# Reordering of the row-sum, weighted-context, bias and second-layer preparation steps across the PE, ACT, DVE and GpSimd streams, with new PSUM bank placement

A Trainium2 kernel in raw Bass, reviewed for correctness before it was run.

## The reference

~~~python
import numpy as np
import jax
import jax.numpy as jnp
def _softmax(x, axis=-1):
    return jax.nn.softmax(x, axis=axis)
def _gelu(x):
    return jax.nn.gelu(x, approximate=True)
def _silu(x):
    return jax.nn.silu(x)
def _sigmoid(x):
    return jax.nn.sigmoid(x)
def _layernorm(x, axis=-1, eps=1e-05):
    m = jnp.mean(x, axis=axis, keepdims=True)
    v = jnp.var(x, axis=axis, keepdims=True)
    return (x - m) / jnp.sqrt(v + eps)
def _scatter_add(tgt, idx, src, axis=0):
    return tgt.at[idx].add(src)
def _segment_sum(src, seg, n):
    return jax.ops.segment_sum(src, seg, n)
kernel_name = 'mk_xattn_seq_d2_seqx_r2_f2312b'
def setup_inputs(seed: int=0):
    np.random.seed(seed)
    _w = jnp.asarray
    def _rec_inputs():
        import jax
        import jax.numpy as jnp
        _rk = jax.random.key(seed)
        x = -0.000125 + 0.9999 * jax.random.normal(jax.random.fold_in(_rk, 1), (32, 256, 512), jnp.float32)
        _lenS = 256 - jax.random.randint(jax.random.fold_in(_rk, 7), (32,), 0, max(1, 256 // 4) + 1, jnp.int32)
        _lenS2 = 256 - jax.random.randint(jax.random.fold_in(_rk, 8), (32,), 0, max(1, 256 // 4) + 1, jnp.int32)
        _ctx_512P = jax.random.normal(jax.random.fold_in(_rk, 11), (32, 16, 256), jnp.float32)
        _ctx_512c = jax.random.dirichlet(jax.random.fold_in(_rk, 511), 0.3 * jnp.ones((16,), jnp.float32), (32, 256))
        _ctx_512t = jnp.einsum('bsk,bkd->bsd', _ctx_512c, _ctx_512P)
        _ctx_512t = _ctx_512t * jax.lax.rsqrt(jnp.mean(jnp.square(_ctx_512t)) + 1e-12) * 0.953939
        ctx_512 = 0.000227908 + 0.99994 * (_ctx_512t + 0.3 * jax.random.normal(jax.random.fold_in(_rk, 611), (32, 256, 256), jnp.float32))
        return (x, ctx_512)
    x, ctx_512 = _rec_inputs()
    def _L0_xattn_setup():
        import jax, jax.numpy as jnp
        import numpy as np
        B, T, E = (8, 2048, 512)
        M, L = (128, 256)
        EPS = 1e-06
        key = jax.random.key(seed)
        ks = jax.random.split(key, 5)
        return {'emb': jax.random.normal(ks[0], (B, T, E), dtype=jnp.float32), 'latent': jax.random.normal(ks[1], (B, M, L), dtype=jnp.float32), 'Wq': jax.random.normal(ks[2], (E, E), dtype=jnp.float32) * (1.0 / np.sqrt(E)), 'bq': jnp.zeros((E,), dtype=jnp.float32), 'Wk': jax.random.normal(ks[3], (L, E), dtype=jnp.float32) * (1.0 / np.sqrt(L)), 'bk': jnp.zeros((E,), dtype=jnp.float32), 'Wv': jax.random.normal(ks[4], (L, E), dtype=jnp.float32) * (1.0 / np.sqrt(L)), 'bv': jnp.zeros((E,), dtype=jnp.float32), 'gamma': jnp.ones((E,), dtype=jnp.float32), 'beta': jnp.zeros((E,), dtype=jnp.float32)}
    _L0_xattn_all = _L0_xattn_setup()
    _L0_xattn_in = {k: v for k, v in _L0_xattn_all.items() if k in ('Wq', 'bq', 'Wk', 'bk', 'Wv', 'bv', 'gamma', 'beta')}
    del _L0_xattn_all
    def _L1_xattn_setup():
        import jax, jax.numpy as jnp
        import numpy as np
        QUERY_DIM = 512
        KEY_DIM = 256
        HIDDEN_DIM = 512
        B, LQ, LK = (8, 1024, 1024)
        key = jax.random.key(seed)
        ks = jax.random.split(key, 10)
        s_q = 1.0 / np.sqrt(QUERY_DIM)
        s_k = 1.0 / np.sqrt(KEY_DIM)
        s_h = 1.0 / np.sqrt(HIDDEN_DIM)
        return {'query': jax.random.normal(ks[0], (B, LQ, QUERY_DIM), jnp.float32), 'key': jax.random.normal(ks[1], (B, LK, KEY_DIM), jnp.float32), 'Wq': jax.random.uniform(ks[2], (QUERY_DIM, HIDDEN_DIM), jnp.float32, -s_q, s_q), 'bq': jax.random.uniform(ks[3], (HIDDEN_DIM,), jnp.float32, -s_q, s_q), 'Wk': jax.random.uniform(ks[4], (KEY_DIM, HIDDEN_DIM), jnp.float32, -s_k, s_k), 'bk': jax.random.uniform(ks[5], (HIDDEN_DIM,), jnp.float32, -s_k, s_k), 'Wv': jax.random.uniform(ks[6], (KEY_DIM, HIDDEN_DIM), jnp.float32, -s_k, s_k), 'bv': jax.random.uniform(ks[7], (HIDDEN_DIM,), jnp.float32, -s_k, s_k), 'Wo': jax.random.uniform(ks[8], (HIDDEN_DIM, QUERY_DIM), jnp.float32, -s_h, s_h), 'bo': jax.random.uniform(ks[9], (QUERY_DIM,), jnp.float32, -s_h, s_h)}
    _L1_xattn_all = _L1_xattn_setup()
    _L1_xattn_in = {k: v for k, v in _L1_xattn_all.items() if k in ('Wq', 'bq', 'Wk', 'bk', 'Wv', 'bv', 'Wo', 'bo')}
    del _L1_xattn_all
    return {'x': x, 'ctx_512': ctx_512, 'L0_xattn_Wq': _L0_xattn_in['Wq'], 'L0_xattn_bq': _L0_xattn_in['bq'], 'L0_xattn_Wk': _L0_xattn_in['Wk'], 'L0_xattn_bk': _L0_xattn_in['bk'], 'L0_xattn_Wv': _L0_xattn_in['Wv'], 'L0_xattn_bv': _L0_xattn_in['bv'], 'L0_xattn_gamma': _L0_xattn_in['gamma'], 'L0_xattn_beta': _L0_xattn_in['beta'], 'L1_xattn_Wq': _L1_xattn_in['Wq'], 'L1_xattn_bq': _L1_xattn_in['bq'], 'L1_xattn_Wk': _L1_xattn_in['Wk'], 'L1_xattn_bk': _L1_xattn_in['bk'], 'L1_xattn_Wv': _L1_xattn_in['Wv'], 'L1_xattn_bv': _L1_xattn_in['bv'], 'L1_xattn_Wo': _L1_xattn_in['Wo'], 'L1_xattn_bo': _L1_xattn_in['bo']}
def reference(x, ctx_512, L0_xattn_Wq, L0_xattn_bq, L0_xattn_Wk, L0_xattn_bk, L0_xattn_Wv, L0_xattn_bv, L0_xattn_gamma, L0_xattn_beta, L1_xattn_Wq, L1_xattn_bq, L1_xattn_Wk, L1_xattn_bk, L1_xattn_Wv, L1_xattn_bv, L1_xattn_Wo, L1_xattn_bo):
    import jax
    import jax.numpy as jnp
    def _L0_xattn_ref(emb, latent, Wq, bq, Wk, bk, Wv, bv, gamma, beta):
        import jax, jax.numpy as jnp
        import numpy as np
        B, T, E = (8, 2048, 512)
        M, L = (128, 256)
        EPS = 1e-06
        q = jnp.einsum('bte,ef->btf', emb, Wq) + bq
        k = jnp.einsum('bml,le->bme', latent, Wk) + bk
        v = jnp.einsum('bml,le->bme', latent, Wv) + bv
        scale = 1.0 / jnp.sqrt(jnp.asarray(E, dtype=q.dtype))
        w = jnp.einsum('bte,bme->btm', q, k) * scale
        w = jax.nn.softmax(w, axis=1)
        pred = jnp.einsum('btm,bme->bte', w, v)
        x = pred + emb
        mu = jnp.mean(x, axis=-1, keepdims=True)
        var = jnp.var(x, axis=-1, keepdims=True)
        return (x - mu) * jax.lax.rsqrt(var + EPS) * gamma + beta
    def _L1_xattn_ref(query, key, Wq, bq, Wk, bk, Wv, bv, Wo, bo):
        import jax, jax.numpy as jnp
        import numpy as np
        QUERY_DIM = 512
        KEY_DIM = 256
        HIDDEN_DIM = 512
        B, LQ, LK = (8, 1024, 1024)
        scale = HIDDEN_DIM ** (-0.5)
        Q = jnp.einsum('bqd,dh->bqh', query, Wq) + bq
        K = jnp.einsum('bkd,dh->bkh', key, Wk) + bk
        V = jnp.einsum('bkd,dh->bkh', key, Wv) + bv
        scores = jnp.einsum('bqh,bkh->bqk', Q, K) * scale
        weights = jax.nn.softmax(scores, axis=-1)
        attended = jnp.einsum('bqk,bkh->bqh', weights, V)
        out = jnp.einsum('bqh,hd->bqd', attended, Wo) + bo
        return query + out
    x = _L0_xattn_ref(x, ctx_512, L0_xattn_Wq, L0_xattn_bq, L0_xattn_Wk, L0_xattn_bk, L0_xattn_Wv, L0_xattn_bv, L0_xattn_gamma, L0_xattn_beta)
    x = _L1_xattn_ref(x, ctx_512, L1_xattn_Wq, L1_xattn_bq, L1_xattn_Wk, L1_xattn_bk, L1_xattn_Wv, L1_xattn_bv, L1_xattn_Wo, L1_xattn_bo)
    return x
_drawn_inputs = setup_inputs
def setup_inputs(seed=0):
    import zlib
    import numpy as np
    out = dict(_drawn_inputs(seed))
    spreads = {'L0_xattn_bq': (0.0, 0.8),
     'L0_xattn_bk': (0.0, 0.1),
     'L0_xattn_bv': (0.0, 0.1),
     'L0_xattn_gamma': (1.0, 0.2),
     'L0_xattn_beta': (0.0, 0.1)}
    factors = {'L1_xattn_Wq': 2.779,
     'L1_xattn_bq': 8.0,
     'L1_xattn_Wk': 2.768,
     'L1_xattn_bk': 8.0,
     'L1_xattn_bv': 3.01}
    for name, (base, spread) in spreads.items():
        noise = np.random.default_rng([zlib.crc32(name.encode()), seed]).standard_normal(out[name].shape)
        drawn = base * np.exp(spread * noise) if base else spread * noise
        out[name] = jnp.asarray(drawn.astype(out[name].dtype))
    for name, factor in factors.items():
        out[name] = (out[name] * factor).astype(out[name].dtype)
    return out
~~~

## The kernel before

This version passed the check below.

Parts that the change does not touch are left out, as marked.

~~~python
from contextlib import ExitStack
import concourse.bass as bass
from concourse import mybir
F32 = mybir.dt.float32
F32R = mybir.dt.float32r
ALU = mybir.AluOpType
ACT = mybir.ActivationFunctionType
AX_X = mybir.AxisListType.X
P = 128
BANKS = 8
LOWEST = -3.4028235e38
EPS = 1e-6
FRONT = {"xT", "cT", "rb", "y", "s0", "rs", "wc", "pr"}
def tiles(name, n):
    return [(name, k) for k in range(n)]
STEADY = (tiles("xT", 4) + tiles("cT", 2) + tiles("y", 2) + tiles("nT", 4) + tiles("rb", 1) + tiles("s0", 2)
          + tiles("y1", 2) + tiles("wc", 2) + tiles("rs", 1) + tiles("s1", 2) + tiles("pr", 2) + tiles("pt", 2)
          + [("pr", 2), ("pc", 0), ("pr", 3), ("pc", 1)] + tiles("out", 4))
PREP0 = tiles("wqT0", 4) + tiles("wkT0", 2) + tiles("wqk0", 2) + tiles("u0", 1)
PREP1A = tiles("wqT1", 4) + tiles("wkT1", 2)
PREP1B = tiles("wvT1", 2) + tiles("wqk1", 2) + tiles("q1", 1) + tiles("u1", 1)
PREP1C = tiles("wvo", 2) + tiles("bo1", 1)
PREP_BANKS = (7, 0, 1, 2, 3, 4, 5, 6, 7) + (0, 1, 2, 3, 4, 5) + (6, 7, 2, 3, 4, 5) + (6, 7, 3)
def place_banks():
    bank, turn = {}, 0
    for t in STEADY:
        if t[0] in ("rb", "rs"):
            bank[t] = (turn + 3) % BANKS
        else:
            bank[t] = turn % BANKS
            turn += 1
    bank.update(zip(PREP0 + PREP1A + PREP1B + PREP1C, PREP_BANKS))
    return bank
BANK = place_banks()
def front_only(order):
    return [t for t in order if t[0] in FRONT]
def insert_after(order, tile, extra):
    at = order.index(tile) + 1
    return order[:at] + extra + order[at:]
FIRST = insert_after(insert_after(insert_after(front_only(STEADY), ("y", 1), PREP1A), ("s0", 1), PREP1B),
                     ("pr", 3), PREP1C)
FIRST = PREP0 + FIRST
LAST = [t for t in STEADY if t[0] not in FRONT]
class Iteration:
    def __init__(self, pairs, known, j=None):
# ... lines 46 to 48 left out
        self.parity = known % 2
    def times(self, per, plus):
        return self.known * per + plus if self.j is None else self.j * (2 * per) + (self.known * per + plus)
    def loads(self):
        n = 16 * (self.known // 2 + 1)
        return n if self.j is None else self.j * 16 + n
    def fill(self, tile):
        b = BANK[tile]
        def upto(order, end):
            return sum(1 for t in order[:end] if BANK[t] == b)
        if self.j is None and self.known == 0:
            return upto(FIRST, FIRST.index(tile) + 1)
        order = LAST if self.j is None and self.known == self.pairs else STEADY
        steady = upto(STEADY, len(STEADY))
        return self.times(steady, upto(FIRST, len(FIRST)) - steady + upto(order, order.index(tile) + 1))
def two_cross_attentions(nc, x, ctx, wq0, bq0, wk0, bk0, wv0, bv0, gamma, beta,
                         wq1, bq1, wk1, bk1, wv1, bv1, wo1, bo1, out):
    S, T, D = x.shape
    M, C = ctx.shape[1:]
    PAIRS = S // 2
    KD, KC = D // P, C // P
    J = 2 * T // P
    RT, RM = T // P, M // P
    SCALE = float(D) ** -0.5
# ... lines 73 to 76 left out
    with ExitStack() as whole:
        def sb(name, shape, dt=F32, scope=whole):
            return scope.enter_context(nc.sbuf_tensor(name, shape, dt))
        def pair(name, shape, scope=whole):
            return sb(name + "_hi", shape, F32R, scope), sb(name + "_lo", shape, F32R, scope)
        def sem(name):
            return whole.enter_context(nc.semaphore(name))
        psum = [whole.enter_context(nc.psum_tensor(f"bank{b}", [P, 512], F32)) for b in range(BANKS)]
        ident = sb("ident", [P, P])
        ones_r = sb("ones_r", [P, P], F32R)
        WQK = [pair("wqk0", [P, KD, C]), pair("wqk1", [P, KD, C])]
        WV0 = pair("wv0", [P, KC, D])
        WVO = pair("wvo", [P, KC, D])
        terms = [sb("terms0", [P, KD + KC + 1]), sb("terms1", [P, KD + KC + 1])]
        ccol = [t[:, KD:KD + KC + 1] for t in terms]
        u_b = [sb("u0_b", [P, D]), sb("u1_b", [P, D])]
        bv0_b = sb("bv0_b", [P, D])
        gamma_b = sb("gamma_b", [P, D])
# ... lines 95 to 97 left out
        XN = [sb("x_even", [P, J, D]), sb("x_odd", [P, J, D])]
        ctxn = sb("ctxn", [P, J, C])
        XT = pair("xT", [P, KD, J * P])
        Y = pair("y", [P, KC, J * P])
        E0 = sb("e0", [P, 2, RM, T])
        N = sb("n", [P, J, D])
        diag = sb("diag", [P, J * P])
        rs = sb("rs", [P, J])
        prod = [sb("prod0", [P, D]), sb("prod1", [P, D])]
        r0 = sb("r0", [P, J])
        r0s = sb("r0s", [P, J])
        RB = sb("rb", [P, J * P])
# ... lines 110 to 125 left out
        W = pair("w", [P, 2, RM, T])
        WC = pair("wc", [P, 2, KC, T])
        CT, CN = [CT_even, CT_odd], [CN_even, CN_odd]
        with ExitStack() as stage1:
# ... lines 130 to 133 left out
            wv1_sb = sb("wv1_sb", [P, KC, D], scope=stage1)
            wvT1 = sb("wvT1", [P, KD, C], scope=stage1)
            wo1_sb = sb("wo1_sb", [P, KD, D], scope=stage1)
            bo1_b = sb("bo1_b", [P, D], scope=stage1)
# ... lines 138 to 143 left out
        NT = pair("nT", [P, KD, J * P])
        Y1 = pair("y1", [P, KC, J * P])
        PT = pair("pt", [P, 2, RM, T])
        PC = pair("pc", [P, 2, KC, T])
        E1 = sb("e1", [P, 2, RT, M])
        R = sb("r", [P, J, D])
        filled = [sem(f"filled{b}") for b in range(BANKS)]
        emptied = [sem(f"emptied{b}") for b in range(BANKS)]
        x_loaded = [sem("x_even_loaded"), sem("x_odd_loaded")]
        ctx_loaded = sem("ctx_loaded")
        ROWS = 4
# ... lines 155 to 189 left out
        def _(sp):
# ... lines 191 to 205 left out
            sp.dma_start(wv0_sb[:], wv0.rearrange("(k p) e -> p k e", p=P)).then_inc(loaded["wv0"], 16)
            for t, v in ((bv0_b, bv0), (gamma_b, gamma), (beta_b, beta), (bo1_b, bo1)):
                sp.dma_start(t[:], v.partition_broadcast(P)).then_inc(rows_in_or_stored, 16)
            sp.dma_start(wq1_sb[:], wq1.rearrange("(k p) e -> p k e", p=P)).then_inc(loaded["wq1"], 16)
            for t, v in ((bq1_b, bq1), (bk1_b, bk1)):
                sp.dma_start(t[:], v.partition_broadcast(P)).then_inc(loaded["rows1"], 16)
            with nc.allow_non_contiguous_dma("two vectors, one element per partition"):
                for t, v in ((gamma_col, gamma), (bv1_col, bv1)):
                    sp.dma_start(t[:], by_partition(v)).then_inc(loaded["cols"], 16)
# ... lines 215 to 242 left out
        def _(pe):
# ... lines 244 to 252 left out
            def product(dst, terms, last=True, first=True):
                for n, (w, m) in enumerate(terms):
                    mm = pe.matmul(dst, w, m, start=first and n == 0, stop=last and n == len(terms) - 1)
                return mm
            def transposes(it, name, k, blocks):
                dst = begin(it, name, k)
                for n, src in enumerate(blocks):
                    mm = pe.transpose(dst[:, n * P:(n + 1) * P], src, ident[:])
                end(mm, name, k)
# ... lines 262 to 292 left out
                            end(mm, "wqT0", e)
                transpose_kv(it, "wkT0", wk0_sb, loaded["wk0"])
                weight_products(it, 0, wqT0, wkT0)
                pe.wait_ge(u_ready, 1)
                spread(it, "u0", terms[0])
            def prepare1a(it):
                pe.wait_ge(loaded["wq1"], 16)
                for e in range(KD):
                    transposes(it, "wqT1", e, [wq1_sb[:, k, e * P:(e + 1) * P] for k in range(KD)])
                transpose_kv(it, "wkT1", wk1_sb, loaded["wk1"])
            def prepare1b(it):
                transpose_kv(it, "wvT1", wv1_sb, loaded["wv1"])
                weight_products(it, 1, wqT1, wkT1)
                pe.wait_ge(dots_ready, (KD + KC + 1) + KD)
                spread(it, "q1", betaq)
                pe.wait_ge(u_ready, 2)
                spread(it, "u1", terms[1])
            def prepare1c(it):
                for g in range(2):
                    wait_emptied(pe, it, "wvT1", g)
                pe.wait_ge(loaded["wo1"], 16)
                pe.wait_ge(loaded["cols"], 16 * 2)
                for c in range(KC):
                    dst = begin(it, "wvo", c)
                    end(product(dst[:, :D], [(wvT1[:, h, c * P:(c + 1) * P], wo1_sb[:, h, :])
                                             for h in range(KD)]), "wvo", c)
                dst = begin(it, "bo1")
                end(product(dst[:, :D], [(bv1_col[:, h:h + 1].to_broadcast([P, P]), wo1_sb[:, h, :])
                                         for h in range(KD)]), "bo1")
            def transpose_inputs(it):
                xn = XN[it.parity]
                pe.wait_ge(x_loaded[it.parity], it.loads())
                for k in range(KD):
# ... lines 326 to 343 left out
            def spread_r0(it):
                pe.wait_ge(r0s_ready, it.times(1, 1))
                spread(it, "rb", r0s)
            def scores0(it):
                ct = CT[it.parity]
# ... lines 349 to 352 left out
                for b in range(2):
                    dst = begin(it, "s0", b)
                    for mt in range(RM):
                        m0 = b * M + mt * P
                        part = dst[:, mt * T:(mt + 1) * T]
# ... lines 358 to 363 left out
            def scores1(it):
                ct = CT[1 - it.parity]
                for c in range(KC):
                    wait_emptied(pe, it, "y1", c)
                for b in range(2):
                    dst = begin(it, "s1", b)
                    for tt in range(RT):
                        t0 = b * T + tt * P
                        terms = []
                        for c in range(KC):
                            terms += passes([h[:, c, t0:t0 + P] for h in Y1],
                                            [h[:, c, b * M:(b + 1) * M] for h in ct])
                        mm = product(dst[:, tt * M:(tt + 1) * M], terms)
                    end(mm, "s1", b)
            def weigh(it, name, b, cn, probs):
                dst = begin(it, name, b)
                for ct in range(KC):
                    terms = []
                    for mt in range(RM):
                        terms += passes([h[:, b * RM + mt, ct * P:(ct + 1) * P] for h in cn],
                                        [h[:, b, mt, :] for h in probs])
                    mm = product(dst[:, ct * T:(ct + 1) * T], terms)
                end(mm, name, b)
            def weigh0(it, b):
                pe.wait_ge(w_lo, it.times(2 * RM, (b + 1) * RM))
                if b == 0:
                    pe.wait_ge(cn_lo, it.times(1, 1))
                weigh(it, "wc", b, CN[it.parity], W)
            def row_sums(it):
                dst = begin(it, "rs")
                end(product(dst[:], [(ones_r[:], h[:, :, mt, :]) for mt in range(RM) for h in W]), "rs")
            def transpose_probs(it, b):
                wait_emptied(pe, it, "s1", b)
                transposes(it, "pt", b, [E1[:, b, tt, mt * P:(mt + 1) * P] for mt in range(RM) for tt in range(RT)])
            def apply(it, name, source, j, left, right):
                b, tt = divmod(j, RT)
                if tt == 0:
                    wait_emptied(pe, it, source, b)
                dst = begin(it, name, j)
                terms = []
                for ct in range(KC):
                    terms += passes([h[:, b, ct, tt * P:(tt + 1) * P] for h in left], [h[:, ct, :] for h in right])
                end(product(dst[:], terms), name, j)
            def iteration(it):
                begin_it = it.j is None and it.known == 0
                if begin_it:
                    prepare0(it)
                if it.front:
                    transpose_inputs(it)
                    project(it, "y", "xT", WQK[0], XT)
                if begin_it:
                    prepare1a(it)
                if it.back:
                    transpose_n(it)
                if it.front:
                    spread_r0(it)
                    scores0(it)
                if begin_it:
                    prepare1b(it)
                if it.back:
                    project(it, "y1", "nT", WQK[1], NT)
                if it.front:
                    weigh0(it, 0)
                    weigh0(it, 1)
                    row_sums(it)
                if it.back:
                    scores1(it)
                if it.front:
                    if begin_it:
                        pe.wait_ge(wv0_ready, 1)
                    apply(it, "pr", "wc", 0, WC, WV0)
                    apply(it, "pr", "wc", 1, WC, WV0)
                if it.back:
                    transpose_probs(it, 0)
                    transpose_probs(it, 1)
                for b in range(2):
                    if it.front:
                        apply(it, "pr", "wc", 2 + b, WC, WV0)
                    if it.back:
                        wait_emptied(pe, it, "pt", b)
                        weigh(it, "pc", b, CN[1 - it.parity], PT)
                if begin_it:
                    prepare1c(it)
                if it.back:
                    for j in range(J):
# ... lines 449 to 453 left out
        def _(act):
            def round_bank(it, name, k, dst, bias=None, scale=None):
                wait_filled(act, it, name, k)
                if bias is not None:
                    i = act.activation(dst, at((name, k))[:], ACT.Identity, bias=bias)
                elif scale is not None:
                    i = act.activation(dst, at((name, k))[:], ACT.Copy, scale=scale)
                else:
                    i = act.activation(dst, at((name, k))[:], ACT.Copy)
                i.then_inc(hi[name] if name in hi else prep_hi, 1)
            def prep_copy(it, name, k, dst, scale=1.0):
                wait_filled(act, it, name, k)
                src = at((name, k))[:, 0:dst.free_size()] if len(dst.shape) == 2 else at((name, k))[:]
                act.activation(dst, src, ACT.Copy, scale=scale).then_inc(emptied[BANK[name, k]], 1)
            def two(t, g):
# ... lines 469 to 474 left out
            def prepare0(it):
                for e in (0, 2):
                    prep_copy(it, "wqT0", e, wqT0[:, e, :])
                prep_copy(it, "wkT0", 0, two(wkT0, 0))
                for k in range(KD):
                    round_weights(it, 0, k, SCALE)
                prep_copy(it, "u0", 0, u_b[0][:])
            def prepare1a(it):
                for e in range(KD):
                    prep_copy(it, "wqT1", e, wqT1[:, e, :])
                for g in range(2):
                    prep_copy(it, "wkT1", g, two(wkT1, g))
            def prepare1b(it):
                for g in range(2):
                    prep_copy(it, "wvT1", g, two(wvT1, g))
                act.wait_ge(gscale_ready, 1)
                for k in range(KD):
                    round_weights(it, 1, k, gscale[:, k:k + 1])
                prep_copy(it, "u1", 0, u_b[1][:])
            def cut_v0(it):
                act.wait_ge(loaded["wv0"], 16)
                act.activation(WV0[0][:], wv0_sb[:], ACT.Copy).then_inc(wv0_hi, 1)
            def prepare1c(it):
                for c in range(KC):
                    round_bank(it, "wvo", c, WVO[0][:, c, :])
            def softmax0(it):
                for b in range(2):
                    act.wait_ge(neg0_ready, it.times(2, b + 1))
                    for mt in range(RM):
                        q = b * RM + mt
                        e = act.activation(E0[:, b, mt, :], E0[:, b, mt, :], ACT.Exp,
                                           bias=neg0[:, q:q + 1], accum_out=sum0[:, q:q + 1])
                    e.then_inc(exp0_ready, 1)
                for b in range(2):
                    act.wait_ge(rinv0_ready, it.times(2, b + 1))
                    for mt in range(RM):
                        q = b * RM + mt
                        act.activation(W[0][:, b, mt, :], E0[:, b, mt, :], ACT.Copy,
                                       scale=rinv0[:, q:q + 1]).then_inc(hi["w"], 1)
            def softmax1(it):
                for b in range(2):
                    act.wait_ge(neg1_ready, it.times(2, b - 1))
                    for tt in range(RT):
                        q = b * RT + tt
                        e = act.activation(E1[:, b, tt, :], at(("s1", b))[:, tt * M:(tt + 1) * M], ACT.Exp,
                                           bias=neg1[:, q:q + 1], accum_out=sum1[:, q:q + 1])
                    e.then_inc(emptied[BANK["s1", b]], 1)
            def biases(it, blocks):
                if blocks[0] == 0:
                    wait_emptied(act, it, "rs")
                for j in blocks:
                    if j >= 2:
                        act.wait_ge(x_biased, it.times(J, j - 1))
                    act.activation(prod[j % 2][:], bv0_b[:], ACT.Copy, scale=rs[:, j:j + 1]).then_inc(bias_ready, 1)
            def row_terms(it, blocks):
                for j in blocks:
                    act.wait_ge(prod_ready, it.times(J, j + 1 - J))
                    act.activation(prod[j % 2][:], prod[j % 2][:], ACT.Copy,
                                   accum_out=r1[:, j:j + 1]).then_inc(r1_ready, 1)
            def halves(t, b):
                return t[:, b].rearrange("p k t -> p (k t)")
            def iteration(it):
                begin_it = it.j is None and it.known == 0
                if begin_it:
                    prepare0(it)
                if it.front:
                    for k in range(KD):
                        round_bank(it, "xT", k, XT[0][:, k, :])
                    for c in range(KC):
                        round_bank(it, "cT", c, CT[it.parity][0][:, c, :])
                    act.wait_ge(ctx_loaded, it.times(16, 16))
                    act.activation(CN[it.parity][0][:], ctxn[:], ACT.Copy).then_inc(hi["cn"], 1)
                    if begin_it:
                        cut_v0(it)
                    for c in range(KC):
                        round_bank(it, "y", c, Y[0][:, c, :], bias=ccol[0][:, c:c + 1])
                if begin_it:
                    prepare1a(it)
                if it.back:
                    for k in range(KD):
                        round_bank(it, "nT", k, NT[0][:, k, :])
                if it.front:
                    prep_copy(it, "rb", 0, RB[:])
                if it.back:
                    row_terms(it, (0, 1))
                if it.front:
                    softmax0(it)
                if begin_it:
                    prepare1b(it)
                if it.back:
                    row_terms(it, (2, 3))
                    for c in range(KC):
                        round_bank(it, "y1", c, Y1[0][:, c, :], bias=ccol[1][:, c:c + 1])
                if it.front:
                    for b in range(2):
                        round_bank(it, "wc", b, halves(WC[0], b))
                    if begin_it:
                        act.wait_ge(rows_in_or_stored, 16 * ROWS)
                    biases(it, (0, 1))
                if begin_it:
                    prepare1c(it)
                if it.back:
                    softmax1(it)
                if it.front:
                    biases(it, (2, 3))
                if it.back:
                    for b in range(2):
                        round_bank(it, "pt", b, halves(PT[0], b))
                    for b in range(2):
                        round_bank(it, "pc", b, halves(PC[0], b))
            run(act, iteration)
        @block.vector
        def _(dve):
            rounded = {"prep": 0, "dots": 0}
            def low(it, name, k, dst, high, bias=None, scale=None, per=0, back=0):
                dve.wait_ge(hi[name], it.times(per, k + 1 - back * per))
                src = at((name, k))[:]
                if bias is not None:
                    i = dve.scalar_tensor_tensor(dst, src, bias, high.bitcast(F32), ALU.add, ALU.subtract)
                else:
                    i = dve.tensor_tensor(dst, src, high.bitcast(F32), ALU.subtract)
                i.then_inc(emptied[BANK[name, k]], 1)
# ... lines 597 to 602 left out
            def low_wqk(it, L, scale_of):
                for g in range(KD // 2):
                    bank = at((f"wqk{L}", g))
                    low_weights(it, f"wqk{L}", g, [[h[:, 2 * g + n, :] for h in WQK[L]] for n in range(2)],
                                [bank[:, n * C:(n + 1) * C] for n in range(2)],
                                [scale_of(2 * g + n) for n in range(2)])
            def dot(dst, a, b):
# ... lines 610 to 661 left out
            def prepare1b(it):
                low_wqk(it, 1, lambda k: gscale[:, k:k + 1])
                wait_filled(dve, it, "q1")
                dve.tensor_tensor(bq1_b[:], at(("q1", 0))[:], bq1_b[:], ALU.add).then_inc(emptied[BANK["q1", 0]], 1)
            def column_terms1(it):
                wait_emptied(dve, it, "q1")
                dve.wait_ge(loaded["wk1"], 16)
                wk_bq(1, wk1_sb, bq1_b, bk1_b)
            def prepare1c(it):
                for c in range(KC):
                    low_weights(it, "wvo", c, [[h[:, c, :] for h in WVO]], [at(("wvo", c))[:]], [1.0])
                wait_filled(dve, it, "bo1")
                dve.wait_ge(rows_in_or_stored, 16 * ROWS)
                dve.tensor_tensor(bo1_b[:], at(("bo1", 0))[:, 0:D], bo1_b[:], ALU.add)\
                   .then_inc(emptied[BANK["bo1", 0]], 1)
                wait_emptied(dve, it, "bo1")
                dve.tensor_tensor(beta_b[:], beta_b[:], bo1_b[:], ALU.add).then_inc(beta_ready, 1)
            def row_terms0(it):
# ... lines 680 to 682 left out
                for j in range(J):
                    if it.j is not None or it.known or j:
                        dve.wait_ge(r0_ready, it.times(J, j))
                    dve.tensor_tensor_reduce(RB[:], XN[it.parity][:, j, :], u_b[0][:], 1.0, 0.0, ALU.mult,
                                             ALU.add, r0[:, j:j + 1]).then_inc(r0_ready, 1)
                dve.wait_ge(r0_ready, it.times(J, J))
                dve.tensor_scalar(r0s[:], r0[:], ccol[0][:, KC:KC + 1], None, ALU.add).then_inc(r0s_ready, 1)
            def maxima0(it):
                for b in range(2):
                    if b == 0:
                        wait_emptied(dve, it, "rb")
                    wait_filled(dve, it, "s0", b)
                    dve.memset(waited[:, b:b + 1], 0.0)
                    for mt in range(RM):
                        q = b * RM + mt
                        i = dve.tensor_tensor_reduce(E0[:, b, mt, :], at(("s0", b))[:, mt * T:(mt + 1) * T],
                                                     RB[:, b * T:(b + 1) * T], 1.0, LOWEST, ALU.add, ALU.max,
                                                     mx0[:, q:q + 1])
                        i.then_inc(*((emptied[BANK["s0", b]], 1) if mt == RM - 1 else (mx0_ready, 1)))
                    dve.wait_ge(mx0_ready, it.times(2, b + 1))
                    wait_emptied(dve, it, "s0", b)
                    q = slice(b * RM, (b + 1) * RM)
                    dve.tensor_scalar(neg0[:, q], mx0[:, q], -1.0, None, ALU.mult).then_inc(neg0_ready, 1)
            def maxima1(it):
                s = ccol[1][:, KC:KC + 1]
                dve.wait_ge(r1_ready, it.times(J, 0))
                for b in range(2):
                    wait_filled(dve, it, "s1", b)
                    q = slice(b * RT, (b + 1) * RT)
                    dve.tensor_reduce(mx1[:, q], at(("s1", b))[:].rearrange("p (t m) -> p t m", t=RT), AX_X,
                                      ALU.max).then_inc(mx1_ready, 1)
                    dve.wait_ge(mx1_ready, it.times(2, b - 1))
# ... lines 715 to 719 left out
            def normalise0(it):
                for b in range(2):
                    dve.wait_ge(exp0_ready, it.times(2, b + 1))
                    q = slice(b * RM, (b + 1) * RM)
                    dve.reciprocal(rinv0[:, q], sum0[:, q]).then_inc(rinv0_ready, 1)
                for b in range(2):
                    for mt in range(RM):
                        q = b * RM + mt
                        dve.wait_ge(hi["w"], it.times(2 * RM, q + 1))
                        dve.scalar_tensor_tensor(W[1][:, b, mt, :], E0[:, b, mt, :], rinv0[:, q:q + 1],
                                                 W[0][:, b, mt, :].bitcast(F32), ALU.mult, ALU.subtract)\
                           .then_inc(w_lo, 1)
            def norm_and_output(it):
                xn = XN[it.parity]
                def add(j):
                    wait_filled(dve, it, "pr", j)
                    dve.wait_ge(x_biased, it.times(J, j + 1))
                    dve.tensor_tensor(xn[:, j, :], at(("pr", j))[:], xn[:, j, :], ALU.add)\
                       .then_inc(emptied[BANK["pr", j]], 1)
                def statistics(j):
                    wait_emptied(dve, it, "pr", j)
                    dve.bn_stats(stats[:, j, :], xn[:, j, :]).then_inc(stats_ready, 1)
                def aggregate(b):
# ... lines 743 to 756 left out
                def cut_pc(b):
                    low(it, "pc", b, halves(PC[1], b), halves(PC[0], b), per=2, back=1)
                def cut_pt(b):
                    low(it, "pt", b, halves(PT[1], b), halves(PT[0], b), per=2, back=1)
                if it.front:
                    add(0)
# ... lines 763 to 765 left out
                if it.back:
                    cut_pt(0)
                    cut_pt(1)
                    wait_emptied(dve, it, "s1", 1)
                    dve.reciprocal(rinv1[:], sum1[:]).then_inc(rinv1_ready, 1)
                if it.front:
# ... lines 772 to 801 left out
                if it.back:
                    output(3)
            def halves(t, b):
                return t[:, b].rearrange("p k t -> p (k t)")
            def iteration(it):
                begin_it = it.j is None and it.known == 0
                if begin_it:
                    prepare0(it)
                if it.front:
                    for k in range(KD):
                        low(it, "xT", k, XT[1][:, k, :], XT[0][:, k, :], per=KD)
                    for c in range(KC):
                        low(it, "cT", c, CT[it.parity][1][:, c, :], CT[it.parity][0][:, c, :], per=KC)
                    row_terms0(it)
                    for c in range(KC):
                        low(it, "y", c, Y[1][:, c, :], Y[0][:, c, :], bias=ccol[0][:, c:c + 1], per=KC)
                if begin_it:
                    prepare1a(it)
                    cut_v0(it)
                if it.back:
                    for k in range(KD):
                        low(it, "nT", k, NT[1][:, k, :], NT[0][:, k, :], per=KD, back=1)
                if it.front:
                    maxima0(it)
                if begin_it:
                    beta_wq1(it)
                if it.front:
                    normalise0(it)
                if begin_it:
                    row_terms1(it)
                    prepare1b(it)
                if it.back:
                    for c in range(KC):
                        low(it, "y1", c, Y1[1][:, c, :], Y1[0][:, c, :], bias=ccol[1][:, c:c + 1], per=KC, back=1)
                if it.front:
                    for b in range(2):
                        low(it, "wc", b, halves(WC[1], b), halves(WC[0], b), per=2)
                    wait_filled(dve, it, "rs")
                    for j in range(J):
                        q = slice(j * P, (j + 1) * P)
                        i = dve.tensor_tensor_reduce(diag[:, q], at(("rs", 0))[:, q], ident[:], 1.0, 0.0, ALU.mult,
                                                     ALU.add, rs[:, j:j + 1])
                    i.then_inc(emptied[BANK["rs", 0]], 1)
                if begin_it:
                    column_terms1(it)
                if it.back:
                    maxima1(it)
                norm_and_output(it)
                if begin_it:
                    prepare1c(it)
            run(dve, iteration)
        @block.gpsimd
        def _(pool):
            pool.memset(ones_r[:].bitcast(F32), 1.0).then_inc(consts_ready, 1)
            pool.memset(ident[:], 0.0).then_inc(ident_ready, 1)
            pool.wait_ge(ident_ready, 1)
            pool.affine_select(out=ident[:], in_=ident[:], compare_op=ALU.not_equal, fill=1.0, base=0,
                               pattern=[[-1, P]], channel_multiplier=1).then_inc(ident_ready, 1)
            pool.memset(minus_half[:], -0.5).then_inc(consts_ready, 1)
            pool.wait_ge(consts_ready, 2)
            def cut_ctx(it):
                pool.wait_ge(hi["cn"], it.times(1, 1))
                pool.tensor_tensor(CN[it.parity][1][:], ctxn[:], CN[it.parity][0][:].bitcast(F32), ALU.subtract)\
                    .then_inc(cn_lo, 1)
            def rstds(it):
                for b in range(2):
                    pool.wait_ge(var_ready, it.times(2, b + 1))
                    q = slice(b * RT, (b + 1) * RT)
                    pool.tensor_tensor(rstd[:, q], var_eps[:, q], minus_half[:, q], ALU.pow).then_inc(rstd_ready, 1)
            def row_products(it):
                for j in range(J):
                    pool.wait_ge(n_ready, it.times(J, j + 1 - J))
                    if j >= 2:
                        pool.wait_ge(r1_ready, it.times(J, j - 1 - J))
                    pool.tensor_tensor(prod[j % 2][:], N[:, j, :], u_b[1][:], ALU.mult).then_inc(prod_ready, 1)
            def add_bias(it):
                xn = XN[it.parity]
                for j in range(J):
                    pool.wait_ge(bias_ready, it.times(J, j + 1))
                    pool.tensor_tensor(xn[:, j, :], prod[j % 2][:], xn[:, j, :], ALU.add).then_inc(x_biased, 1)
            def scale_n(it):
                pool.wait_ge(rows_in_or_stored, it.times(16, 16 * (ROWS - 1)))
                for j in range(J):
                    pool.tensor_tensor(R[:, j, :], N[:, j, :], gamma_b[:], ALU.mult).then_inc(scaled_ready, 1)
            def add_beta(it):
                for j in range(J):
                    pool.wait_ge(scaled_ready, it.times(J, j + 1 - J))
                    pool.tensor_tensor(R[:, j, :], R[:, j, :], beta_b[:], ALU.add).then_inc(resid_ready, 1)
            def iteration(it):
                if it.front:
                    cut_ctx(it)
                if it.back:
                    row_products(it)
                    scale_n(it)
                if it.front:
                    add_bias(it)
                if it.back:
                    add_beta(it)
                if it.front:
                    rstds(it)
            def guarded(it):
                if it.j is None and it.known == 0:
                    iteration(it)
                    wait_emptied(pool, it, "u1")
                    pool.wait_ge(beta_ready, 1)
                else:
                    iteration(it)
            run(pool, guarded)
_INS = ['x', 'ctx_512', 'L0_xattn_Wq', 'L0_xattn_bq', 'L0_xattn_Wk', 'L0_xattn_bk', 'L0_xattn_Wv', 'L0_xattn_bv',
        'L0_xattn_gamma', 'L0_xattn_beta', 'L1_xattn_Wq', 'L1_xattn_bq', 'L1_xattn_Wk', 'L1_xattn_bk',
        'L1_xattn_Wv', 'L1_xattn_bv', 'L1_xattn_Wo', 'L1_xattn_bo']
def kernel(**inputs):
    import numpy as _np
# ... lines 915 to 919 left out
    for name in _INS:
        a = _np.ascontiguousarray(inputs[name])
        arrays[f"in_{name}_dram"] = a
        args.append(nc.dram_tensor(f"in_{name}_dram", a.shape, _mybir.dt.from_np(a.dtype), kind="ExternalInput").ap())
    args.append(nc.dram_tensor("out_0_dram", inputs['x'].shape, _mybir.dt.float32, kind="ExternalOutput").ap())
# ... lines 925 to 928 left out
~~~

## The change

The change forms the softmax row sums before the weighted context, so that the bias products and GpSimd's bias additions start earlier. The spread of the second layer's row vector `u1` leaves the middle of the first pass and joins the last preparation group, with banks reassigned to match. GpSimd's row products and beta additions are split in two, so that the bias additions interleave with the residual work. The arithmetic is meant to stay the same.

~~~diff
--- before.py
+++ after.py
@@ -13,20 +13,20 @@
 FRONT = {"xT", "cT", "rb", "y", "s0", "rs", "wc", "pr"}
 def tiles(name, n):
     return [(name, k) for k in range(n)]
 STEADY = (tiles("xT", 4) + tiles("cT", 2) + tiles("y", 2) + tiles("nT", 4) + tiles("rb", 1) + tiles("s0", 2)
-          + tiles("y1", 2) + tiles("wc", 2) + tiles("rs", 1) + tiles("s1", 2) + tiles("pr", 2) + tiles("pt", 2)
+          + tiles("y1", 2) + tiles("rs", 1) + tiles("wc", 2) + tiles("s1", 2) + tiles("pr", 2) + tiles("pt", 2)
           + [("pr", 2), ("pc", 0), ("pr", 3), ("pc", 1)] + tiles("out", 4))
 PREP0 = tiles("wqT0", 4) + tiles("wkT0", 2) + tiles("wqk0", 2) + tiles("u0", 1)
 PREP1A = tiles("wqT1", 4) + tiles("wkT1", 2)
-PREP1B = tiles("wvT1", 2) + tiles("wqk1", 2) + tiles("q1", 1) + tiles("u1", 1)
-PREP1C = tiles("wvo", 2) + tiles("bo1", 1)
-PREP_BANKS = (7, 0, 1, 2, 3, 4, 5, 6, 7) + (0, 1, 2, 3, 4, 5) + (6, 7, 2, 3, 4, 5) + (6, 7, 3)
+PREP1B = tiles("wvT1", 2) + tiles("wqk1", 2) + tiles("q1", 1)
+PREP1C = tiles("u1", 1) + tiles("wvo", 2) + tiles("bo1", 1)
+PREP_BANKS = (7, 0, 1, 2, 3, 4, 5, 6, 7) + (0, 1, 2, 3, 4, 5) + (6, 7, 2, 3, 4) + (3, 6, 7, 4)
 def place_banks():
     bank, turn = {}, 0
     for t in STEADY:
         if t[0] in ("rb", "rs"):
-            bank[t] = (turn + 3) % BANKS
+            bank[t] = (turn + (3 if t[0] == "rb" else 5)) % BANKS
         else:
             bank[t] = turn % BANKS
             turn += 1
     bank.update(zip(PREP0 + PREP1A + PREP1B + PREP1C, PREP_BANKS))
@@ -304,11 +304,11 @@
                 transpose_kv(it, "wvT1", wv1_sb, loaded["wv1"])
                 weight_products(it, 1, wqT1, wkT1)
                 pe.wait_ge(dots_ready, (KD + KC + 1) + KD)
                 spread(it, "q1", betaq)
+            def prepare1c(it):
                 pe.wait_ge(u_ready, 2)
                 spread(it, "u1", terms[1])
-            def prepare1c(it):
                 for g in range(2):
                     wait_emptied(pe, it, "wvT1", g)
                 pe.wait_ge(loaded["wo1"], 16)
                 pe.wait_ge(loaded["cols"], 16 * 2)
@@ -384,13 +384,13 @@
                                         [h[:, b, mt, :] for h in probs])
                     mm = product(dst[:, ct * T:(ct + 1) * T], terms)
                 end(mm, name, b)
             def weigh0(it, b):
-                pe.wait_ge(w_lo, it.times(2 * RM, (b + 1) * RM))
                 if b == 0:
                     pe.wait_ge(cn_lo, it.times(1, 1))
                 weigh(it, "wc", b, CN[it.parity], W)
             def row_sums(it):
+                pe.wait_ge(w_lo, it.times(2 * RM, 2 * RM))
                 dst = begin(it, "rs")
                 end(product(dst[:], [(ones_r[:], h[:, :, mt, :]) for mt in range(RM) for h in W]), "rs")
             def transpose_probs(it, b):
                 wait_emptied(pe, it, "s1", b)
@@ -422,11 +422,11 @@
                     prepare1b(it)
                 if it.back:
                     project(it, "y1", "nT", WQK[1], NT)
                 if it.front:
+                    row_sums(it)
                     weigh0(it, 0)
                     weigh0(it, 1)
-                    row_sums(it)
                 if it.back:
                     scores1(it)
                 if it.front:
                     if begin_it:
@@ -489,13 +489,13 @@
                     prep_copy(it, "wvT1", g, two(wvT1, g))
                 act.wait_ge(gscale_ready, 1)
                 for k in range(KD):
                     round_weights(it, 1, k, gscale[:, k:k + 1])
-                prep_copy(it, "u1", 0, u_b[1][:])
             def cut_v0(it):
                 act.wait_ge(loaded["wv0"], 16)
                 act.activation(WV0[0][:], wv0_sb[:], ACT.Copy).then_inc(wv0_hi, 1)
             def prepare1c(it):
+                prep_copy(it, "u1", 0, u_b[1][:])
                 for c in range(KC):
                     round_bank(it, "wvo", c, WVO[0][:, c, :])
             def softmax0(it):
                 for b in range(2):
@@ -565,19 +565,19 @@
                     row_terms(it, (2, 3))
                     for c in range(KC):
                         round_bank(it, "y1", c, Y1[0][:, c, :], bias=ccol[1][:, c:c + 1])
                 if it.front:
-                    for b in range(2):
-                        round_bank(it, "wc", b, halves(WC[0], b))
                     if begin_it:
                         act.wait_ge(rows_in_or_stored, 16 * ROWS)
                     biases(it, (0, 1))
+                    for b in range(2):
+                        round_bank(it, "wc", b, halves(WC[0], b))
+                if it.back:
+                    softmax1(it)
+                if it.front:
+                    biases(it, (2, 3))
                 if begin_it:
                     prepare1c(it)
-                if it.back:
-                    softmax1(it)
-                if it.front:
-                    biases(it, (2, 3))
                 if it.back:
                     for b in range(2):
                         round_bank(it, "pt", b, halves(PT[0], b))
                     for b in range(2):
@@ -833,16 +833,16 @@
                 if it.back:
                     for c in range(KC):
                         low(it, "y1", c, Y1[1][:, c, :], Y1[0][:, c, :], bias=ccol[1][:, c:c + 1], per=KC, back=1)
                 if it.front:
-                    for b in range(2):
-                        low(it, "wc", b, halves(WC[1], b), halves(WC[0], b), per=2)
                     wait_filled(dve, it, "rs")
                     for j in range(J):
                         q = slice(j * P, (j + 1) * P)
                         i = dve.tensor_tensor_reduce(diag[:, q], at(("rs", 0))[:, q], ident[:], 1.0, 0.0, ALU.mult,
                                                      ALU.add, rs[:, j:j + 1])
                     i.then_inc(emptied[BANK["rs", 0]], 1)
+                    for b in range(2):
+                        low(it, "wc", b, halves(WC[1], b), halves(WC[0], b), per=2)
                 if begin_it:
                     column_terms1(it)
                 if it.back:
                     maxima1(it)
@@ -867,10 +867,10 @@
                 for b in range(2):
                     pool.wait_ge(var_ready, it.times(2, b + 1))
                     q = slice(b * RT, (b + 1) * RT)
                     pool.tensor_tensor(rstd[:, q], var_eps[:, q], minus_half[:, q], ALU.pow).then_inc(rstd_ready, 1)
-            def row_products(it):
-                for j in range(J):
+            def row_products(it, blocks):
+                for j in blocks:
                     pool.wait_ge(n_ready, it.times(J, j + 1 - J))
                     if j >= 2:
                         pool.wait_ge(r1_ready, it.times(J, j - 1 - J))
                     pool.tensor_tensor(prod[j % 2][:], N[:, j, :], u_b[1][:], ALU.mult).then_inc(prod_ready, 1)
@@ -882,22 +882,24 @@
             def scale_n(it):
                 pool.wait_ge(rows_in_or_stored, it.times(16, 16 * (ROWS - 1)))
                 for j in range(J):
                     pool.tensor_tensor(R[:, j, :], N[:, j, :], gamma_b[:], ALU.mult).then_inc(scaled_ready, 1)
-            def add_beta(it):
-                for j in range(J):
+            def add_beta(it, blocks):
+                for j in blocks:
                     pool.wait_ge(scaled_ready, it.times(J, j + 1 - J))
                     pool.tensor_tensor(R[:, j, :], R[:, j, :], beta_b[:], ALU.add).then_inc(resid_ready, 1)
             def iteration(it):
                 if it.front:
                     cut_ctx(it)
                 if it.back:
-                    row_products(it)
+                    row_products(it, (0, 1))
                     scale_n(it)
+                    row_products(it, (2, 3))
+                    add_beta(it, (0, 1))
                 if it.front:
                     add_bias(it)
                 if it.back:
-                    add_beta(it)
+                    add_beta(it, (2, 3))
                 if it.front:
                     rstds(it)
             def guarded(it):
                 if it.j is None and it.known == 0:
~~~

## The check

The check is the build for the chip, then a run in the instruction-level simulator with its race detector on. The run must end, and the outputs must be finite and agree with the reference within bounds. The ways it can end:

A. it passes
B. a data race: two accesses to the same memory (SBUF, PSUM or DRAM) that nothing orders, a PSUM bank conflict among them
C. a semaphore race: a wait that different increments can meet, or an increment or clear that is not ordered with a wait and can change what the wait sees
D. deadlock or hang: instructions wait on each other for ever, whether the build finds the cycle, the simulator stops, or the run times out
E. NaN or inf turns up in an output or on the way
F. wrong values: finite, but they differ from the reference by more than the check allows
G. a read of memory that was never written or still holds another tile's data, or an access out of bounds
H. the build refuses the kernel: no space, an operand or instruction that the hardware rules do not allow, or a check of the builder such as low-precision accumulation
I. the chip stops the program with an error

## The review, before the run

**Bank table.** `rs` now stands before `wc`, where `turn` is 16, so (16+5)%8 = 5, the bank it had before. `rb` is (12+3)%8 = 7. No steady tile moves. The preparation lists hold 9+6+5+4 = 24 tiles and `PREP_BANKS` holds 24 entries, so `zip` drops nothing.

FIRST by bank, where it changed:
- Bank 3: wkT0_0, xT3, wqT1_3, wqk1_1, u1 (5 fills).
- Bank 4: wkT0_1, cT0, wkT1_0, s0_0, q1, pr0, bo1 (7).
- Bank 5: wqk0_0, cT1, wkT1_1, s0_1, rs, pr1 (6).

PE issues tiles in this order: `prepare1b` ends at q1, then rs, wc, pr0 to pr3, u1, wvo, bo1. `fill` derives every count from the lists, and the later passes add the FIRST total. GpSimd's `wait_emptied(pool, it, "u1")` becomes emptied[3] >= 5. Only ACT's u1 copy can supply the fifth increment, because xT3 of the next pass is filled after it.

**First pass, deadlock.**
- u1 needs `u_ready` 2. The old PE order needed that before wc, so it does not depend on the later `column_terms1`.
- u1 also needs wqk1_1 emptied, which DVE's `prepare1b` does.
- bo1 needs pr0 emptied by `add(0)`, which needs `x_biased` 1, hence ACT's `biases(0)`; all of these come earlier in their streams.
- ACT's `prepare1c` now follows `biases(2,3)`, which wait only for GpSimd's first two additions. DVE consumes wvo after `norm_and_output`. There is no cycle.

**W.** `row_sums` waits for `w_lo` 4·known+4, which covers both halves and both batches, and `weigh0` follows on PE. The last reader is now wc1. ACT waits for its fill in `round_bank(it, "wc", ...)` before it rewrites W[0], and DVE waits for `hi["wc"]` before W[1].

**rs.** ACT waits for emptied[5]. DVE rewrites rs a pass later, after `add(3)` waited for `x_biased` 4, and therefore after ACT's last read.

**prod.** `row_products(2)` and `(3)` wait for `r1_ready` 1 and 2. `biases(0,1)` follow `row_terms(2,3)` on ACT. The rs wait also goes through DVE's y1 cuts, which waited for ACT work issued after those row terms. `biases(2,3)` wait for `x_biased`.

**scale_n: least trust.** It used to follow all four row products, so `n_ready` 4 was already awaited. Now only `n_ready` 2 has been awaited when it reads N blocks 2 and 3.
- In pass 1, `guarded` waited for `beta_ready`. DVE raises that in `prepare1c`, after pass 0's whole `norm_and_output`.
- In pass i >= 2, `rows_in_or_stored` must reach 64+16(i-1), so the store of pass i-1 has landed. That store needs `output(3)`, the last DVE step of `norm_and_output`, and only DVE can write N.

Both chains order the read. They rely on DVE's in-order completion, as does the rs loop, where only the last reduction increments.

**Overwriting N.** `row_products(2,3)` now follow `scale_n`, so `scaled_ready` no longer covers them. DVE's `maxima1` waits for `r1_ready` 4, which implies all four products are done, before `norm_and_output` writes N.

**Waiting for the store earlier.** ACT's `row_terms(2,3)` now depend indirectly on the previous store. That store depends on the previous pass, so no cycle shows. SP's body is not fully visible.

**R.** Each `add_beta` block waits for its `scaled_ready` count. `resid_ready` still rises by four per pass, in block order.

**Stage-1 memory reused.** ACT writes NT only after pass 1's y is filled, which follows DVE's xT cuts and so `prepare1c`. GpSimd writes R after `beta_ready`. PE's reads of wvT1 and wo1 precede bo1's fill.

**terms[1].** PE's u1 read may now overlap `column_terms1`. The column terms occupy columns KD onward and the spread needs the first KD, so the bytes are disjoint. The omitted helper bodies leave a small doubt.

Operands, shapes, dtypes and formulas are unchanged, so numerics and legality should hold.

A 0.87, B 0.05, C 0.01, D 0.04, E 0.003, F 0.015, G 0.005, H 0.005, I 0.002.

Forecast: A

## The result

The version passed the check.

## Which parts matter

Each of these was run through the same check:

- the change without its part at lines 17 to 28 (from `+ tiles("y1", 2) + tiles("wc", 2) + tiles("rs", 1) + tiles("s1", 2) + `) of the kernel before: deadlocked ("DeadlockException: Deadlock detected! / simulate(): machine quiescent with 38 timeline(s) still parked — deadlock: /   core 0 I-1742: parked on SemWait { wait: SyncWait { sync_type: semaphore, id: 113, ant_name: Some("emptied5"), wait_mode: sem_ge_imm, wait_value: Some(6), wait_reg: None }, receive_overhead_ns: 8 }")
- the change without its part at lines 308 to 393 (from `pe.wait_ge(u_ready, 2)`) of the kernel before: failed with a data race ("RaceCondition: Single-core race (core 0) / WRITE(w_hi) without proper synchronization with prior op READ(w_hi) which is PE instruction #365, but this WRITE is only synchronized with PE instructions through #340. / Prior Instruction I-697 :  PE Matmult wait:S[emptied5]>=R[PE_tmp_665] out=[dt.float32@bank5_set:[[512, 128], [1, 512]]] in=[dt.float32r@w_hi_set:[[1024, 128], [512, 2], [1, 256]], dt.float32r@ones_r_set:[[128, 128], [1, 128]]] start_tensor_calc=True stop_tensor_calc=False tile_size=(128, 128) tile_position=(0, 0) ")
- the change without its part at lines 426 to 498 (from `weigh0(it, 0)`) of the kernel before: failed with a data race ("RaceCondition: Single-core race (core 0) / READ(w_hi) without proper synchronization with prior op WRITE(w_hi) which is Activation instruction #30, but this READ is only synchronized with Activation instructions through #25. / Prior Instruction I-1718 : ACT Activation wait:S[rinv0_ready]>=1 out=[dt.float32r@w_hi_set:[[1024, 128], [1, 256]]] in=[dt.float32@e0_set:[[1024, 128], [1, 256]], 0, dt.float32@rinv0_set:[[4, 128], [1, 1]], 0] func=ActivationFunctionType.Copy  update:S[w_hi_ready]++1")

## Why

The version passed, and three runs with a part left out show which edits hold each other up.

**The order of the bank lists must match PE's program order.** The first pass now issues q1, `rs`, `wc`, the four `pr` tiles and only then `u1`. The new lists say the same: `PREP1C = tiles("u1", 1) + ...` is inserted after `("pr", 3)`. `fill` counts tiles of a bank in list order, so bank 5 holds wqk0_0, cT1, wkT1_1, s0_1, `rs`, pr1, and `rs` is the fifth fill. Bank 3 holds wkT0_0, xT3, wqT1_3, wqk1_1, `u1`.

With the old lists kept, `u1` lies in bank 5 as its fifth fill, and `rs` becomes the sixth. In PE's code order `rs` comes first and `u1` several tiles later. The bank's fifth emptying is ACT's copy of `u1`, so PE's `rs` waits for a tile that PE itself has yet to issue. That run deadlocked. The printed wait, `emptied5` at 6, is the value of `wait_emptied(act, it, "rs")` under those lists; the message names no engine, and `begin` is left out, so the match comes from counting. Bank numbers alone would not show this: `rs` stays in bank 5 in both versions.

**One wait on `w_lo` now guards two readers of `W`.** `pe.wait_ge(w_lo, it.times(2 * RM, 2 * RM))` moved into `row_sums`, and `row_sums(it)` moved ahead of `weigh0`. Each half needs the other.

- With the old helper bodies and the new order, `row_sums` comes first and has no wait on `W`. The run reported a write of `w_hi` not ordered with an earlier PE read whose operands are `ones_r` and `w_hi` and whose output is bank 5, which is the row sum. The printed instruction waits only on `emptied5`. That run also kept PE's `u1` in `prepare1b`, which is not part of the reported access.
- With the new bodies and the old order, `weigh0` comes first and has no wait on `w_lo`. The run reported a read of `w_hi` not ordered with ACT's write that waits for `rinv0_ready>=1`. That value is `it.times(2, b + 1)` with `known` 0 and `b` 0, so the write belongs to the first pass. In that variant the last `wait_ge` written in PE's `prepare1b` is on `dots_ready`, before the spread of q1, and nothing printed waits on `w_lo` before `weigh0`.

In the version that passed, `w_lo` counts 2·RM increments per pass, one for each `scalar_tensor_tensor` into `W[1]`. Each of those first waited for `hi["w"]`, so one wait covers both halves of `W`.

**Rewriting `W`.** The last reader is now the `wc` product. ACT waits for that fill in `round_bank(it, "wc", ...)` before the next pass rewrites `W[0]`, and DVE's `low(it, "wc", ...)` waits for `hi["wc"]`.

**`u1` on ACT.** Its copy moved behind `biases(it, (2, 3))`, in step with PE. Left in `prepare1b`, it would stand before the `wc` rounding while PE's `u1` stands after `pr`, which needs that rounding. By reading, that is a cycle. The third run contained this mismatch as well but stopped at the race, so the cycle alone was not run.

**GpSimd.** `scale_n` now reads blocks 2 and 3 of `N` before `n_ready` 4 has been awaited. The full run raised no race there, which agrees with the chains through `beta_ready` and `rows_in_or_stored`. No run left out the GpSimd part or the reordering of `wc` and the biases on ACT and DVE, so the evidence does not settle which of their waits are essential.

## On a chip

The pass says nothing of whether the new order is faster: the Trainium skill's page "SBUF — State Buffer" states that a VectorE instruction with two SBUF inputs contends with a GpSimd instruction that reads SBUF, so that the later of the two waits for the other to finish, which could eat into the overlap sought by the split GpSimd work. Whether the indirect orderings of `N` hold under a chip's timings was also not run; for that, nothing is shown beyond the code and the race detector's silence.

## The review in hindsight

The forecast was right. Two steps decided it. The first was recounting the fills per bank from the new lists and setting them against PE's order ("PE issues tiles in this order"); the run with the old lists shows that exactly this agreement prevents a deadlock. The second was noting that `row_sums` waits for the full `w_lo` count and that `weigh0` follows on PE; two runs show that breaking either half is a race.

The place named as least trusted, `scale_n`, was closed with a chain for the first back pass and one for later passes, and the full run raised nothing there. No run isolates it, so the choice of weakest place is neither confirmed nor refuted. The review could have said that the `w_lo` wait and the call order are a coupled pair.

## What to carry to other kernels

When a reordering lets one wait serve two readers, check that the reader carrying the wait comes first in the engine's stream, in every kind of pass; here either half of the move without the other was a data race. When semaphore counts are derived from a list, recount them per bank or slot against the order in which the engine issues its work. A list that is out of step with the program can make an engine wait for its own later instruction, even though the reordered tile keeps its bank.
